# A change to a kernel

A Trainium2 kernel in Tile for eight cores. Each change is traced through the code before it is run; then its result is given, and at the end why.

## The inputs

From the reference program:

~~~python
kernel_name = 'mk_macaron_d1_jaxref_r2_db6366'
~~~

The reference program's inputs, by name, type and shape, before any split over the cores:

~~~text
L0_attn_x: bfloat16 [4, 2048, 512]
L0_attn_norm_w: bfloat16 [512]
L0_attn_W_in: bfloat16 [512, 2048]
L0_attn_conv_w: bfloat16 [1024, 1, 4]
L0_attn_conv_b: bfloat16 [1024]
L0_attn_W_x: bfloat16 [1024, 33]
L0_attn_w_dt: bfloat16 [1024]
L0_attn_b_dt: bfloat16 [1024]
L0_attn_A_log: bfloat16 [1024, 16]
L0_attn_D_param: bfloat16 [1024]
L0_attn_W_out: bfloat16 [1024, 512]
L0_ffn_weight: bfloat16 [512, 512]
L0_ffn_bias: bfloat16 [512]
~~~

## The kernel

This version passes the check below. Lines that stand in the diff are not repeated here, as marked.

~~~python
# ... lines 1 to 3 stand in the diff
    CoreAddress,
    get_dma_mask_from_physical,
    logical_to_physical_core_id,
)
F32 = mybir.dt.float32
BF = mybir.dt.bfloat16
# ... lines 10 to 25 stand in the diff
    return {
        "L0_attn_x": (pair, None, None),
        "L0_attn_conv_w": ("hbm", None, None),
        "L0_attn_conv_b": ("hbm",),
        "L0_attn_W_x": ("hbm", None),
        "L0_attn_w_dt": ("hbm",),
        "L0_attn_b_dt": ("hbm",),
        "L0_attn_A_log": ("hbm", None),
        "L0_attn_D_param": ("hbm",),
    }
def phys(arm, r):
    return logical_to_physical_core_id(arm.logical - arm.logical % 8 + r, arm.node_id_4)
def route(arm, r):
    tgt = phys(arm, r)
    ca = CoreAddress.from_physical(tgt)
    return dict(
        pid=ca.pnc,
        routing_id=ca.rid,
        dma_engine_mask=get_dma_mask_from_physical(int(arm) % 128, tgt),
    )
def n_engines(arm, src, dst):
    return bin(get_dma_mask_from_physical(phys(arm, src), phys(arm, dst))).count("1")
def kernel(tc, ins, outs):
    nc = tc.nc
    out = outs[0]
# ... lines 51 to 97 stand in the diff
        w_in = ins["L0_attn_W_in"]
        for part in range(2):
            SY.dma_start(
                out=win[:, :, part * 512:(part + 1) * 512],
# ... lines 102 to 425 stand in the diff
~~~

## The check

Each version is built for the chip and then run in the instruction-level simulator with its race detector on. The run must end, and the outputs must be finite and agree with the reference within bounds. A version can fail by a data race, a semaphore race, a deadlock, NaN or inf, wrong values, a read of memory that it has not written, or a refusal by the build. The simulator fills memory that was never written with NaN and refuses most reads of bytes that still belong to an earlier tile. Tile gives a tile its slot at its first write; tiles of one tag take their slots in the order in which the code first writes them, while other ready work may be reordered; a deadlock over slots is found when the kernel is built.

## Change 1, to the kernel above

~~~diff
--- before.py
+++ after.py
@@ -1,3 +1,4 @@
+import contextlib
 from concourse import mybir
 import concourse.bass as bass
 from concourse.libnrt import (
@@ -10,16 +11,17 @@
 AF = mybir.ActivationFunctionType
 ALU = mybir.AluOpType
 AX = mybir.AxisListType
+EngineType = mybir.EngineType
 POOL = mybir.EngineType.Pool
 SP = mybir.EngineType.SP
-T = 2048
 DM = 512
 NST = 16
-S = 256
-H = S // 2
-NCH = T // S
-NTB = S // 128
-NTT = H // 128
+SIZES = [256, 512, 512, 512, 256]
+START = [sum(SIZES[:i]) for i in range(len(SIZES))]
+NCH = len(SIZES)
+NA = 10
+DVE_EVERY = 10
+ROUND = 1048576.0
 G8 = [list(range(8))]
 def input_shard_spec():
     pair = ("core_a", "core_b")
@@ -51,47 +53,42 @@
     V, G, ACT, PE, SY = nc.vector, nc.gpsimd, nc.scalar, nc.tensor, nc.sync
     x_in = ins["L0_attn_x"]
     half = SY.partition_id() % 2
-    import contextlib
-    stack = contextlib.ExitStack()
-    with stack:
-        pool = lambda name, bufs, **k: stack.enter_context(
-            tc.tile_pool(name=name, bufs=bufs, **k)
-        )
+    with contextlib.ExitStack() as stack:
+        def pool(name, bufs, **k):
+            return stack.enter_context(tc.tile_pool(name=name, bufs=bufs, **k))
         cst = pool("cst", 1)
-        lnd = pool("lnd", 1)
         w1 = pool("w1", 1)
         w2 = pool("w2", 2)
         w3 = pool("w3", 3)
-        abuf = pool("abuf", 10)
-        psb = pool("psb", 3, space=bass.MemoryType.PSUM)
-        psy = pool("psy", 2, space=bass.MemoryType.PSUM)
-        psg = pool("psg", 3, space=bass.MemoryType.PSUM)
+        w6 = pool("w6", 6)
+        abuf = pool("abuf", NA)
+        cbuf = pool("cbuf", 14)
+        dbuf = pool("dbuf", 10)
+        psb = pool("psb", 2, space=bass.MemoryType.PSUM)
+        psy = pool("psy", 1, space=bass.MemoryType.PSUM)
+        psg = pool("psg", 2, space=bass.MemoryType.PSUM)
         dr = pool("dr", 1, space=bass.MemoryType.DRAM)
-        def gps(dt=F32):
-            return psg.tile([128, 512], F32, name="gps", tag="gps") if dt == F32 else psg.tile(
-                [128, 4, 128], BF, name="gpsb", tag="gps"
+        stack.enter_context(
+            tc.manual_schedule(
+                engines={EngineType.PE, EngineType.DVE, EngineType.Activation, EngineType.Pool, EngineType.SP}
             )
-        ident = cst.tile([128, 128], BF, name="ident")
-        G.memset(ident[:], 1.0)
-        G.affine_select(
-            out=ident[:], in_=ident[:], pattern=[[1, 128]], compare_op=ALU.is_equal,
-            fill=0.0, base=0, channel_multiplier=-1,
         )
-        ones = cst.tile([128, 128], BF, name="ones")
-        G.memset(ones[:], 1.0)
-        ones32 = cst.tile([128, 128], F32, name="ones32")
-        G.memset(ones32[:], 1.0)
-        mhalf = cst.tile([128, 1], F32, name="mhalf")
-        G.memset(mhalf[:], -0.5)
+        def gps():
+            return psg.tile([128, 512], F32, name="gps", tag="gps")
+        def gpsb():
+            return psg.tile([128, 4, 128], BF, name="gpsb", tag="gps")
+        def act_copy(o, i, **k):
+            ACT.activation(o, i, AF.Copy, **k)
+        x_tiles = {}
+        def load_x(c):
+            for i in range(SIZES[c] // 256):
+                xt = w2.tile([128, DM], BF, name="xt", tag=f"xt{i}")
+                off = half * (SIZES[c] // 2) + (START[c] + i * 128)
+                SY.dma_start(out=xt[:], in_=x_in[0, bass.ds(off, 128), :])
+                x_tiles[c, i] = xt
+        load_x(0)
         wtile = cst.tile([128, 4, DM], BF, name="wtile")
         SY.dma_start(out=wtile[:], in_=ins["L0_ffn_weight"][:, :].rearrange("(m p) k -> p m k", p=128))
-        x_tiles = {}
-        def load_x(c):
-            for i in range(NTT):
-                xt = w2.tile([128, DM], BF, name="xt", tag="xt")
-                SY.dma_start(out=xt[:], in_=x_in[0, bass.ds(half * H + (c * S + i * 128), 128), :])
-                x_tiles[c, i] = xt
-        load_x(0)
         fbias = cst.tile([1, DM], BF, name="fbias")
         SY.dma_start(out=fbias[:], in_=ins["L0_ffn_bias"][:].unsqueeze(0))
         win = cst.tile([128, 4, 1024], BF, name="win")
@@ -102,324 +99,486 @@
                 in_=w_in[:, bass.ds(half * 512 + part * 1024, 512)].rearrange("(k p) n -> p k n", p=128),
             )
         vecs = cst.tile([128, 4, 8], BF, name="vecs")
-        for i, nm in enumerate(["conv_b", "w_dt", "b_dt", "D_param", "norm_w"]):
+        for i, nm in enumerate(["norm_w", "conv_b", "w_dt", "b_dt", "D_param"]):
             SY.dma_start(
                 out=vecs[:, :, i:i + 1],
                 in_=ins["L0_attn_" + nm][:].rearrange("(b p o) -> p b o", p=128, o=1),
             )
         cw = cst.tile([128, 4, 4], BF, name="cw")
         SY.dma_start(out=cw[:], in_=ins["L0_attn_conv_w"][:, 0, :].rearrange("(b p) k -> p b k", p=128))
-        wxr = cst.tile([128, 4, 33], BF, name="wxr")
-        SY.dma_start(out=wxr[:], in_=ins["L0_attn_W_x"][:, :].rearrange("(b p) k -> p b k", p=128))
+        wx = cst.tile([128, 4, 33], BF, name="wx")
+        SY.dma_start(out=wx[:], in_=ins["L0_attn_W_x"][:, :].rearrange("(b p) k -> p b k", p=128))
         alog = cst.tile([128, 4, NST], BF, name="alog")
         SY.dma_start(out=alog[:], in_=ins["L0_attn_A_log"][:, :].rearrange("(b p) k -> p b k", p=128))
         wout = cst.tile([128, 8, DM], BF, name="wout")
         SY.dma_start(out=wout[:], in_=ins["L0_attn_W_out"][:, :].rearrange("(b p) k -> p b k", p=128))
-        V.tensor_scalar(fbias[:], fbias[:], 0.5, None, ALU.mult)
+        ident = cst.tile([128, 128], BF, name="ident")
+        G.memset(ident[:], 1.0)
+        G.affine_select(
+            out=ident[:], in_=ident[:], pattern=[[1, 128]], compare_op=ALU.is_equal,
+            fill=0.0, base=0, channel_multiplier=-1,
+        )
+        mhalf = cst.tile([128, 2], F32, name="mhalf")
+        G.memset(mhalf[:], -0.5)
+        ones = cst.tile([1, 128], BF, name="ones")
+        G.memset(ones[:], 1.0)
+        id32 = cst.tile([128, 128], F32, name="id32")
+        G.tensor_copy(id32[:], ident[:])
+        halo = cst.tile([128, 4, 3], BF, name="halo")
+        G.memset(halo[:], 0.0)
+        state = cst.tile([128, NST, 4], F32, name="state")
         vec32 = cst.tile([128, 4, 8], F32, name="vec32")
-        V.tensor_copy(vec32[:, :, 0:5], vecs[:, :, 0:5])
         cw32 = cst.tile([128, 4, 4], F32, name="cw32")
-        V.tensor_copy(cw32[:], cw[:])
+        aneg = cst.tile([128, 4, NST], F32, name="aneg")
+        cdiag = cst.tile([128, 4, 4, 128], BF, name="cdiag")
+        ddiag = cst.tile([128, 4, 128], BF, name="ddiag")
+        wdT = cst.tile([128, 4, DM], BF, name="wdT")
         def vec(i, b):
             return vec32[:, b, i:i + 1]
-        wxp = cst.tile([128, 4, 33], BF, name="wxp")
-        V.memset(wxp[:], 0.0)
-        V.tensor_copy(wxp[:, :, 0:16], wxr[:, :, 17:33])
-        V.tensor_copy(wxp[:, :, 32:33], wxr[:, :, 0:1])
-        aneg = cst.tile([128, 4, NST], F32, name="aneg")
-        ACT.activation(aneg[:], alog[:], AF.Exp)
-        V.tensor_scalar(aneg[:], aneg[:], -1.0, None, ALU.mult)
-        cdiag = cst.tile([128, 4, 4, 128], BF, name="cdiag")
-        ddiag = cst.tile([128, 4, 128], BF, name="ddiag")
-        for b in range(4):
-            for k in range(4):
-                V.tensor_scalar(cdiag[:, b, k, :], ident[:], cw32[:, b, k:k + 1], None, ALU.mult)
-            V.tensor_scalar(ddiag[:, b, :], ident[:], vec(3, b), None, ALU.mult)
-            V.tensor_scalar(win[:, b, :], win[:, b, :], vec(4, b), None, ALU.mult)
-        halo = cst.tile([128, 4, 3], BF, name="halo")
-        V.memset(halo[:], 0.0)
-        state = cst.tile([128, 4, NST], F32, name="state")
-        V.memset(state[:], 0.0)
-        xall = [lnd.tile([128, 2, 4, H], BF, name=f"xall{c}") for c in range(NCH)]
-        yall = [lnd.tile([128, 8, H], BF, name=f"yall{c}") for c in range(NCH)]
-        rland = [lnd.tile([33, S], F32, name=f"rland{c}") for c in range(NCH)]
-        bland = [lnd.tile([128, NTB, NST], F32, name=f"bland{c}") for c in range(NCH)]
-        oland = [dr.tile([8, H, DM], BF, name=f"oland{c}") for c in range(NCH)]
-        cdram = [dr.tile([NST, S], BF, name=f"cdram{c}") for c in range(NCH)]
+        XMAX = max(SIZES) // 2
+        xall = [cst.tile([128, 2, 4, XMAX], BF, name=f"xall{c}") for c in range(2)]
+        yall = [cst.tile([128, 8, SIZES[c] // 2], BF, name=f"yall{c}") for c in range(NCH)]
+        bland = [cst.tile([128, SIZES[c] // 128, 33], F32, name=f"bland{c}") for c in range(NCH)]
+        oland = [dr.tile([8, SIZES[c] // 2, DM], BF, name=f"oland{c}") for c in range(NCH)]
+        cdram = [dr.tile([NST, SIZES[c]], BF, name=f"cdram{c}") for c in range(NCH)]
         cc = stack.enter_context(
             tc.collective(
                 replica_groups=G8,
-                shared_outs=[t[:] for t in xall + yall + rland + bland + oland],
+                shared_outs=[t[:] for t in xall + yall + bland + oland],
                 sems=4 * NCH,
             )
         )
-        def rsqrt(dst, src, eps):
-            G.tensor_scalar(dst, src, eps, None, ALU.add)
-            G.tensor_tensor(dst, dst, mhalf[:], ALU.pow)
-        def stats(src):
-            st = w3.tile([128, 6], F32, name="st", tag="st")
-            V.bn_stats(st[:], src)
-            mv = w3.tile([128, 2], F32, name="mv", tag="mv")
-            V.bn_aggr(mv[:], st[:])
-            r = w3.tile([128, 2], F32, name="rs", tag="rs")
-            rsqrt(r[:, 0:1], mv[:, 1:2], 1e-5)
-            return mv, r
-        def quant(xm, r, eng):
-            x3 = xm.rearrange("p (b k) -> p b k", k=32)
-            sc = w2.tile([128, 3, 16], F32, name="qs", tag="qs")
-            am, s, inv = sc[:, 0, :], sc[:, 1, :], sc[:, 2, :]
-            V.tensor_reduce(am, x3, AX.X, ALU.max, apply_absolute_value=True)
-            if r is not None:
-                V.tensor_scalar(am, am, r, None, ALU.mult)
-            V.tensor_scalar(s, am, 1.0 / 7.5, 1e-30, ALU.mult, ALU.max)
-            V.reciprocal(inv, s)
-            if r is not None:
-                V.tensor_scalar(inv, inv, r, None, ALU.mult)
-            vv = w1.tile([128, 16, 32], F32, name="qv", tag="qv")
-            eng.tensor_tensor(vv[:], x3, inv.unsqueeze(2).to_broadcast([128, 16, 32]), ALU.mult)
-            mm = w1.tile([128, 16, 32], F32, name="qm", tag="qm")
-            ACT.activation(mm[:], vv[:], AF.Abs, scale=1048576.0)
-            eng.tensor_scalar(mm[:], mm[:], 1048576.0, None, ALU.max)
-            eng.tensor_tensor(vv[:], vv[:], mm[:], ALU.add)
-            q = w1.tile([128, 16, 32], BF, name="qq", tag="qq")
-            eng.tensor_tensor(q[:], vv[:], mm[:], ALU.subtract)
-            xd = w2.tile([128, 16, 32], BF, name="xd", tag="xd")
-            eng.tensor_tensor(xd[:], q[:], s.unsqueeze(2).to_broadcast([128, 16, 32]), ALU.mult)
-            return xd[:].rearrange("p b k -> p (b k)")
-        def transpose4(dst, src, evac):
-            p = gps(BF)
-            for k in range(4):
-                PE.transpose(p[:, k, :], src[:, k * 128:(k + 1) * 128], ident[:])
-            evac(dst, p[:])
-        def act_copy(o, i):
-            ACT.activation(o, i, AF.Copy)
-        wdT = cst.tile([128, 4, DM], BF, name="wdT")
-        for m in range(4):
-            xm = w2.tile([128, DM], F32, name="xm", tag="xm")
-            V.tensor_copy(xm[:], wtile[:, m, :])
-            wd = quant(xm[:], None, V)
-            transpose4(
-                wdT[:, :, m * 128:(m + 1) * 128], wd,
-                lambda o, i: ACT.activation(o, i, AF.Copy, scale=0.5),
-            )
-        def ffn(xd, res_bf):
-            xdT = w2.tile([128, 4, 128], BF, name="xdT", tag="xdT")
-            transpose4(xdT[:], xd, act_copy)
-            p = gps()
-            PE.matmul(p[:], ident[:], res_bf, start=True, stop=False)
-            PE.matmul(p[:], ones[0:1, :], fbias[:], start=False, stop=False)
-            for k in range(4):
-                PE.matmul(p[:], xdT[:, k, :], wdT[:, k, :], start=False, stop=(k == 3))
-            return p
-        def centred(src, mv):
-            nm = w3.tile([128, 1], F32, name="nm", tag="nm")
-            V.tensor_scalar(nm[:], mv[:, 0:1], -1.0, None, ALU.mult)
-            xm = w2.tile([128, DM], F32, name="xm", tag="xm")
-            ACT.activation(xm[:], src, AF.Identity, bias=nm[:])
-            return xm
         def send(arms_fn, engines=(POOL,)):
             for arm in tc.SwitchCoreId(list(engines), n=128):
                 arms_fn(arm, arm.logical % 8)
+        def quant_steps(xms, rs, res, vp):
+            n = len(xms)
+            sc = [w2.tile([128, 2, 16], F32, name="qs", tag=f"qs{i}") for i in range(n)]
+            x3 = [x[:].rearrange("p (b k) -> p b k", k=32) for x in xms]
+            for i in range(n):
+                V.tensor_reduce(sc[i][:, 0, :], x3[i], AX.X, ALU.max, apply_absolute_value=True)
+            for i in range(n):
+                V.tensor_scalar(
+                    sc[i][:, 0, :], sc[i][:, 0, :], 1.0 / 7.5 if rs is None else rs[i][1], 1e-30, ALU.mult, ALU.max
+                )
+            for i in range(n):
+                V.reciprocal(sc[i][:, 1, :], sc[i][:, 0, :])
+            if rs is not None:
+                for i in range(n):
+                    V.tensor_scalar(sc[i][:, 1, :], sc[i][:, 1, :], rs[i][0], None, ALU.mult)
+            yield 1
+            aa, qq = [], []
+            for i in range(n):
+                vp.tensor_tensor(x3[i], x3[i], sc[i][:, 1, :].unsqueeze(2).to_broadcast([128, 16, 32]), ALU.mult)
+            yield n
+            for i in range(n):
+                aa.append(w1.tile([128, DM], F32, name="aa", tag=f"aa{i}"))
+                ACT.activation(aa[i][:], xms[i][:], AF.Abs, scale=ROUND)
+            yield 1
+            for i in range(n):
+                V.scalar_tensor_tensor(xms[i][:], aa[i][:], ROUND, xms[i][:], ALU.max, ALU.add)
+            for i in range(n):
+                qq.append(w1.tile([128, DM], BF, name="qq", tag=f"qq{i}"))
+                V.scalar_tensor_tensor(qq[i][:], aa[i][:], ROUND, xms[i][:], ALU.max, ALU.subtract, reverse1=True)
+            yield 1
+            for i in range(n):
+                q3 = qq[i][:].rearrange("p (b k) -> p b k", k=32)
+                vp.tensor_tensor(q3, q3, sc[i][:, 0, :].unsqueeze(2).to_broadcast([128, 16, 32]), ALU.mult)
+                res.append(qq[i])
+            yield n
+        def transpose4(src):
+            p = gpsb()
+            for k in range(4):
+                PE.transpose(p[:, k, :], src[:, k * 128:(k + 1) * 128], ident[:])
+            return p
+        def ln_centre(srcs, xms, rs):
+            n = len(srcs)
+            mv = w2.tile([128, 2, 2], F32, name="mv", tag="mv")
+            for i in range(n):
+                st = w2.tile([128, 6], F32, name="st", tag="st")
+                V.bn_stats(st[:], srcs[i])
+                V.bn_aggr(mv[:, i, :], st[:])
+            nm = w2.tile([128, 2], F32, name="nm", tag="nm")
+            V.tensor_scalar(nm[:, 0:n], mv[:, 0:n, 0], -1.0, None, ALU.mult)
+            yield 0
+            r = w2.tile([128, 2, 2], F32, name="rr", tag="rr")
+            G.tensor_scalar(r[:, 0, 0:n], mv[:, 0:n, 1], 1e-5, 1.0, ALU.add, ALU.mult)
+            G.tensor_tensor(r[:, 0, 0:n], r[:, 0, 0:n], mhalf[:, 0:n], ALU.pow)
+            G.tensor_scalar(r[:, 1, 0:n], r[:, 0, 0:n], 1.0 / 7.5, 0.0, ALU.mult, ALU.add)
+            for i in range(n):
+                xm = w1.tile([128, DM], F32, name="xm", tag=f"xm{i}")
+                ACT.activation(xm[:], srcs[i], AF.Identity, bias=nm[:, i:i + 1])
+                xms.append(xm)
+                rs.append((r[:, 0, i:i + 1], r[:, 1, i:i + 1]))
+            yield 2
+        def ffn_steps(xds, residuals, consume):
+            n = len(xds)
+            for i in range(n):
+                p = transpose4(xds[i])
+                yield 1
+                xdT = w1.tile([128, 4, 128], BF, name="xdT", tag=f"xdT{i}")
+                act_copy(xdT[:], p[:])
+                yield 1
+                p = gps()
+                PE.matmul(p[:], ident[:], residuals[i], start=True, stop=False)
+                PE.matmul(p[:], ones[:], fbias[:], start=False, stop=False)
+                for k in range(4):
+                    PE.matmul(p[:], xdT[:, k, :], wdT[:, k, :], start=False, stop=(k == 3))
+                yield 1
+                consume(i, p)
+                yield 0
+        def drain(gen):
+            for _ in gen:
+                pass
         bases = {}
-        st8 = {}
-        def pro1(c, eng):
+        ch_of = {}
+        ctl = dict(block=False, ahead=lambda: 99)
+        def front(c, vp, need):
+            S = SIZES[c]
+            H = S // 2
+            NT, NTB = H // 128, S // 128
+            xts = [x_tiles.pop((c, i)) for i in range(NT)]
+            xms, rs, xds = [], [], []
+            yield from ln_centre([t[:] for t in xts], xms, rs)
+            if c == 0:
+                yield from weights()
+            yield from quant_steps(xms, rs, xds, vp)
+            x1s = []
+            def keep(i, p):
+                x1 = w1.tile([128, DM], BF, name="x1", tag=f"x1{i}")
+                act_copy(x1[:], p[:])
+                x1s.append(x1)
+            yield from ffn_steps(xds, [t[:] for t in xts], keep)
+            mv = w2.tile([128, 2, 2], F32, name="mv2", tag="mv2")
+            for i in range(NT):
+                st = w2.tile([128, 6], F32, name="st", tag="st")
+                V.bn_stats(st[:], x1s[i][:])
+                V.bn_aggr(mv[:, i, :], st[:])
+            yield 0
+            r = w2.tile([128, 2, 2], F32, name="r2", tag="r2")
+            f = w2.tile([128, 2, 4], F32, name="f2", tag="f2")
+            for i in range(NT):
+                G.tensor_scalar(r[:, i, 0:1], mv[:, i, 1:2], 1e-5, 1.0, ALU.add, ALU.mult)
+                G.tensor_scalar(r[:, i, 1:2], mv[:, i, 1:2], 1.0 + 1e-6, 1e-11, ALU.mult, ALU.add)
+                G.tensor_tensor(r[:, i, :], r[:, i, :], mhalf[:], ALU.pow)
+            yield 1
+            for i in range(NT):
+                V.tensor_scalar(f[:, i, 0:2], r[:, i, :], mv[:, i, 0:1], -1.0, ALU.mult, ALU.mult)
+                V.tensor_scalar(f[:, i, 2:3], r[:, i, 0:1], 1.0, None, ALU.add)
+            yield 0
+            xns = []
+            for i in range(NT):
+                xn = w1.tile([128, DM], BF, name="xn", tag=f"xn{i}")
+                ACT.activation(xn[:], x1s[i][:], AF.Identity, scale=r[:, i, 1:2], bias=f[:, i, 1:2])
+                xns.append(xn)
+            yield 1
+            xnT = w1.tile([128, 4, H], BF, name="xnT", tag="xnT")
+            for i in range(NT):
+                p = transpose4(xns[i][:])
+                base = w3.tile([128, DM], BF, name="base", tag=f"base{i}")
+                ACT.activation(base[:], x1s[i][:], AF.Identity, scale=f[:, i, 2:3], bias=f[:, i, 0:1])
+                bases[c, i] = base
+                act_copy(xnT[:, :, i * 128:(i + 1) * 128], p[:])
+                yield 1
             sem = cc.sems[4 * c]
-            xnT = w2.tile([128, 4, H], BF, name="xnT", tag="xnT")
-            for i in range(NTT):
-                xt = x_tiles.pop((c, i))
-                mv, r = stats(xt[:])
-                xm = centred(xt[:], mv)
-                xd = quant(xm[:], r[:, 0:1], eng)
-                p = ffn(xd, xt[:])
-                mv2, r2 = stats(p[:])
-                f = w3.tile([128, 5], F32, name="lnf", tag="lnf")
-                V.scalar_tensor_tensor(f[:, 0:1], r2[:, 0:1], mv2[:, 1:2], r2[:, 0:1], ALU.mult, ALU.mult)
-                rsqrt(f[:, 1:2], f[:, 0:1], 1e-6)
-                V.tensor_scalar(f[:, 2:3], f[:, 1:2], r2[:, 0:1], None, ALU.mult)
-                V.tensor_scalar(f[:, 3:4], mv2[:, 0:1], f[:, 2:3], -1.0, ALU.mult, ALU.mult)
-                V.tensor_scalar(f[:, 4:5], mv2[:, 0:1], r2[:, 0:1], -1.0, ALU.mult, ALU.mult)
-                V.tensor_scalar(r2[:, 1:2], r2[:, 0:1], 1.0, None, ALU.add)
-                xn = w2.tile([128, DM], BF, name="xn", tag="xn")
-                ACT.activation(xn[:], p[:], AF.Identity, scale=f[:, 2:3], bias=f[:, 3:4])
-                base = w3.tile([128, DM], BF, name="base", tag=f"base{i}")
-                ACT.activation(base[:], p[:], AF.Identity, scale=r2[:, 1:2], bias=f[:, 4:5])
-                bases[c, i] = base
-                transpose4(xnT[:, :, i * 128:(i + 1) * 128], xn[:], act_copy)
-            def go(arm, r):
-                for tgt in (r, r ^ 1):
-                    cc.remote_dma(xall[c][:, r % 2], xnT[:], remote_sem=sem, **route(arm, tgt))
+            land = xall[c % 2]
+            def go(arm, rk):
+                for tgt in (rk, rk ^ 1):
+                    for k in range(1 if H == XMAX else 4):
+                        if H == XMAX:
+                            d, s = land[:, rk % 2], xnT[:]
+                        else:
+                            d, s = land[:, rk % 2, k, 0:H], xnT[:, k, :]
+                        cc.remote_dma(d, s, remote_sem=sem, **route(arm, tgt))
             send(go)
-            cc.wait_inc(sem, 32, acquire=[xall[c][:]])
-            if c + 1 < NCH:
-                load_x(c + 1)
-        def pro2(c):
-            xp = w2.tile([128, 4, S + 3], BF, name="xp", tag="xp")
+            cc.wait_inc(sem, 32 * (1 if H == XMAX else 4), acquire=[land[:]])
+            yield 4
+            xp = w1.tile([128, 4, S + 3], BF, name="xp", tag="xp")
             G.tensor_copy(xp[:, :, 0:3], halo[:])
-            xc = w2.tile([128, 4, S], BF, name="xc", tag="xc")
+            xc = w1.tile([128, 4, S], BF, name="xc", tag="xc")
             sz = w2.tile([128, 4, S], BF, name="sz", tag="sz")
             def proj(col):
                 p = gps()
-                for hh in range(2):
-                    for k in range(4):
-                        PE.matmul(
-                            p[:, hh * H:(hh + 1) * H], win[:, k, col:col + 128], xall[c][:, hh, k, :],
-                            start=(k == 0 and hh == 0), stop=(k == 3), skip_group_check=True,
-                        )
+                for k in range(4):
+                    PE.matmul(p[:, 0:S], win[:, k, col:col + 128], land[:, :, k, 0:H], start=(k == 0), stop=(k == 3))
                 return p
             for b in range(4):
                 p = proj(b * 128)
+                yield 1
                 act_copy(xp[:, b, 3:3 + S], p[:, 0:S])
             G.tensor_copy(halo[:], xp[:, :, S:S + 3])
+            while ctl["ahead"]() < need:
+                yield 1
+            ctl["block"] = True
             for b in range(4):
                 p = gps()
                 for k in range(4):
                     PE.matmul(p[:, 0:S], cdiag[:, b, k, :], xp[:, b, k:k + S], start=(k == 0), stop=(k == 3))
-                ACT.activation(xc[:, b, :], p[:, 0:S], AF.Silu, bias=vec(0, b))
+                ACT.activation(xc[:, b, :], p[:, 0:S], AF.Silu, bias=vec(1, b))
+                yield 1
             for b in range(4):
                 p = proj(512 + b * 128)
                 ACT.activation(sz[:, b, :], p[:, 0:S], AF.Silu)
-            st8[c] = dict(xc=xc, sz=sz)
-        def pro3(c):
-            d = st8[c]
-            xc = d["xc"]
-            sem = cc.sems[4 * c + 1]
-            pr = gps()
-            for b in range(4):
-                PE.matmul(pr[0:33, 0:S], wxp[:, b, :], xc[:, b, :], start=(b == 0), stop=(b == 3))
-            prow = w2.tile([33, S], F32, name="prow", tag="prow")
-            act_copy(prow[:], pr[0:33, 0:S])
+                yield 1
+            ctl["block"] = False
             pt = gps()
             for tb in range(NTB):
                 for b in range(4):
                     PE.matmul(
-                        pt[:, tb * 16:(tb + 1) * 16], xc[:, b, tb * 128:(tb + 1) * 128], wxr[:, b, 1:17],
+                        pt[:, tb * 33:(tb + 1) * 33], xc[:, b, tb * 128:(tb + 1) * 128], wx[:, b, :],
                         start=(b == 0 and tb == 0), stop=(b == 3), skip_group_check=True,
                     )
-            pbt = w2.tile([128, NTB, NST], F32, name="pbt", tag="pbt")
-            act_copy(pbt[:].rearrange("p a b -> p (a b)"), pt[:, 0:NTB * 16])
-            def go(arm, r):
-                rt = route(arm, r ^ 1)
-                cc.remote_dma(rland[c][:], prow[:], remote_sem=sem, **rt)
-                cc.remote_dma(bland[c][:], pbt[:], remote_sem=sem, **rt)
-            send(go)
-            cc.wait_inc(sem, 32, acquire=[rland[c][:], bland[c][:]])
-            crow = w2.tile([NST, S], BF, name="crow", tag="crow")
-            V.tensor_tensor(crow[:], prow[0:NST, :], rland[c][0:NST, :], ALU.add)
+            yield 1
+            par = w1.tile([128, NTB, 33], F32, name="par", tag="par")
+            act_copy(par[:].rearrange("p a b -> p (a b)"), pt[:, 0:NTB * 33])
+            sem2 = cc.sems[4 * c + 1]
+            def go2(arm, rk):
+                cc.remote_dma(bland[c][:], par[:], remote_sem=sem2, **route(arm, rk ^ 1))
+            send(go2)
+            cc.wait_inc(sem2, 16, acquire=[bland[c][:]], block_collective=(c + 2 < NCH))
+            yield 4
+            bs = w2.tile([128, NTB, 33], F32, name="bs", tag="bs")
+            V.tensor_tensor(bs[:], par[:], bland[c][:], ALU.add)
+            cbf = w1.tile([128, NTB, NST], BF, name="cbf", tag="cbf")
+            V.tensor_copy(cbf[:], bs[:, :, 17:33])
+            yield 1
+            pc = gps()
+            for tb in range(NTB):
+                PE.matmul(pc[0:NST, tb * 128:(tb + 1) * 128], cbf[:, tb, :], ident[:], start=True, stop=True,
+                          skip_group_check=True)
+            pd = gps()
+            for tb in range(NTB):
+                PE.matmul(pd[:, tb * 128:(tb + 1) * 128], bs[:, tb, 0:1].to_broadcast([128, 128]), id32[:],
+                          start=True, stop=True, skip_group_check=True)
+            yield 1
+            crow = w1.tile([NST, S], BF, name="crow", tag="crow")
+            act_copy(crow[:], pc[0:NST, 0:S])
             SY.dma_start(out=cdram[c][:], in_=crow[:])
-            cb = w2.tile([128, NST, S], BF, name="cb", tag="cb")
-            SY.dma_start(
-                out=cb[:].rearrange("p n s -> p (n s)"),
-                in_=cdram[c][:].rearrange("n s -> (n s)").partition_broadcast(128),
-            )
-            bs = w2.tile([128, NTB, NST], F32, name="bs", tag="bs")
-            V.tensor_tensor(bs[:], pbt[:], bland[c][:], ALU.add)
-            dgs = []
+            d = dict(xc=xc, sz=sz, bs=bs, cb=[], dg=[])
+            ch_of[c] = d
+            for n in range(4):
+                feed(c, n)
+            while not ctl.get("exps_done", lambda: True)():
+                yield 1
+            while ctl["ahead"]() < 5 and c > 0:
+                break
+            dt = w1.tile([128, 4, S], F32, name="dt", tag="dt")
+            u = w1.tile([128, 4, S], BF, name="u", tag="u")
+            for b in range(4):
+                ACT.activation(dt[:, b, :], pd[:, 0:S], AF.Softplus, scale=vec(2, b), bias=vec(3, b))
+            d["dt"] = dt
+            d["ready"] = True
+            uT = w2.tile([128, NTB, 4, 128], BF, name="uT", tag="uT")
+            for b in range(4):
+                (V if b < 2 or c == 0 else G).tensor_tensor(u[:, b, :], dt[:, b, :], xc[:, b, :], ALU.mult)
+            yield 1
             for tb in range(NTB):
-                dg = w2.tile([128, NST, 128], BF, name="dg", tag=f"dg{tb}")
-                G.affine_select(
-                    out=dg[:], in_=bs[:, tb, :].unsqueeze(2).to_broadcast([128, NST, 128]),
-                    pattern=[[0, NST], [1, 128]], compare_op=ALU.is_equal, fill=0.0, base=0,
-                    channel_multiplier=-1,
-                )
-                dgs.append(dg)
-            pd = gps()
-            PE.matmul(pd[:, 0:S], ones32[32:33, :], prow[32:33, :], start=True, stop=False)
-            PE.matmul(pd[:, 0:S], ones32[32:33, :], rland[c][32:33, :], start=False, stop=True)
-            dt = w2.tile([128, 4, S], F32, name="dt", tag="dt")
-            u = w1.tile([128, 4, S], BF, name="u", tag="u")
-            for b in range(4):
-                ACT.activation(dt[:, b, :], pd[:, 0:S], AF.Softplus, scale=vec(1, b), bias=vec(2, b))
-            for b in range(4):
-                V.tensor_tensor(u[:, b, :], dt[:, b, :], xc[:, b, :], ALU.mult)
-            uT = w2.tile([128, NTB, 4, 128], BF, name="uT", tag="uT")
-            for tb in range(NTB):
-                p = gps(BF)
+                p = gpsb()
                 for b in range(4):
                     PE.transpose(p[:, b, :], u[:, b, tb * 128:(tb + 1) * 128], ident[:])
                 act_copy(uT[:, tb], p[:])
-            d.update(cb=cb, dgs=dgs, dt=dt, uT=uT)
-            d["y"] = w2.tile([128, 2, 4, H], BF, name="y", tag="y")
-        def scan(c, b):
-            d = st8[c]
-            py = psy.tile([128, S], F32, name="py", tag="py")
-            PE.matmul(py[:], ddiag[:, b, :], d["xc"][:, b, :], start=True, stop=False)
-            h = w2.tile([128, NST, S], BF, name="h", tag="h")
-            for g in range(4):
-                for n in range(4 * g, 4 * g + 4):
-                    a = abuf.tile([128, S], F32, name="a", tag="a")
-                    ACT.activation(a[:], d["dt"][:, b, :], AF.Exp, scale=aneg[:, b, n:n + 1])
-                    pb = psb.tile([128, S], F32, name="pb", tag="pb")
-                    for tb in range(NTB):
-                        PE.matmul(
-                            pb[:, tb * 128:(tb + 1) * 128], d["uT"][:, tb, b, :], d["dgs"][tb][:, n, :],
-                            start=(tb == 0), stop=True, skip_group_check=True,
-                        )
-                    V.tensor_tensor_scan(h[:, n, :], a[:], pb[:], state[:, b, n:n + 1], ALU.mult, ALU.add)
-                ch = w3.tile([128, 4, S], BF, name="ch", tag="ch")
-                G.tensor_tensor(ch[:], h[:, 4 * g:4 * g + 4, :], d["cb"][:, 4 * g:4 * g + 4, :], ALU.mult)
-                for i in range(4):
-                    PE.matmul(py[:], ident[:], ch[:, i, :], start=False, stop=(g == 3 and i == 3))
-            V.tensor_copy(state[:, b, :], h[:, :, S - 1])
-            for hh in range(2):
-                V.tensor_tensor(
-                    d["y"][:, hh, b, :], py[:, hh * H:(hh + 1) * H], d["sz"][:, b, hh * H:(hh + 1) * H], ALU.mult
-                )
-        def exch_y(c):
-            d = st8[c]
+            d["uT"] = uT
+            d["y"] = w1.tile([128, 2, 4, H], BF, name="y", tag="y")
+            yield 0
+        def feed(c, n):
+            S = SIZES[c]
+            NTB = S // 128
+            d = ch_of[c]
+            cb = cbuf.tile([128, S], BF, name="cb", tag="cb")
+            SY.dma_start(out=cb[:], in_=cdram[c][n, :].partition_broadcast(128))
+            d["cb"].append(cb)
+            dg = dbuf.tile([128, NTB, 128], BF, name="dg", tag="dg")
+            G.affine_select(
+                out=dg[:], in_=d["bs"][:, :, 1 + n:2 + n].to_broadcast([128, NTB, 128]),
+                pattern=[[0, NTB], [1, 128]], compare_op=ALU.is_equal, fill=0.0, base=0, channel_multiplier=-1,
+            )
+            d["dg"].append(dg)
+        def weights():
+            V.tensor_scalar(fbias[:], fbias[:], 0.5, None, ALU.mult)
+            for m0 in (0, 2):
+                xms, wds = [], []
+                for m in (m0, m0 + 1):
+                    xm = w1.tile([128, DM], F32, name="xm", tag=f"wm{m % 2}")
+                    act_copy(xm[:], wtile[:, m, :])
+                    xms.append(xm)
+                yield from quant_steps(xms, None, wds, V)
+                for m in (m0, m0 + 1):
+                    p = transpose4(wds[m % 2][:])
+                    act_copy(wdT[:, :, m * 128:(m + 1) * 128], p[:], scale=0.5)
+            V.tensor_copy(vec32[:, :, 0:5], vecs[:, :, 0:5])
+            V.tensor_copy(cw32[:], cw[:])
+            for b in range(4):
+                V.tensor_scalar(win[:, b, :], win[:, b, :], vec(0, b), None, ALU.mult)
+            ACT.activation(aneg[:], alog[:], AF.Exp)
+            G.tensor_scalar(aneg[:], aneg[:], -1.0, 0.0, ALU.mult, ALU.add)
+            for b in range(4):
+                for k in range(4):
+                    G.tensor_scalar(cdiag[:, b, k, :], ident[:], cw32[:, b, k:k + 1], 1.0, ALU.mult, ALU.mult)
+                G.tensor_scalar(ddiag[:, b, :], ident[:], vec(4, b), 1.0, ALU.mult, ALU.mult)
+        def back(c, vp):
+            S = SIZES[c]
+            H = S // 2
+            NT = H // 128
+            d = ch_of[c]
             sem = cc.sems[4 * c + 2]
-            def go(arm, r):
-                j = r % 2
-                for tgt in (r, r ^ 1):
-                    cc.remote_dma(
-                        yall[c][:, 4 * j:4 * j + 4], d["y"][:, tgt % 2], remote_sem=sem, **route(arm, tgt)
-                    )
+            def go(arm, rk):
+                j = rk % 2
+                for tgt in (rk, rk ^ 1):
+                    cc.remote_dma(yall[c][:, 4 * j:4 * j + 4], d["y"][:, tgt % 2], remote_sem=sem, **route(arm, tgt))
             send(go)
             cc.wait_inc(sem, 32, acquire=[yall[c][:]])
-        def epi(c, eng):
-            sem = cc.sems[4 * c + 3]
-            outs_t = []
-            for i in range(NTT):
+            yield 4
+            x2s, xms, rs, xds, ots = [], [], [], [], []
+            for i in range(NT):
                 p = gps()
                 PE.matmul(p[:], ident[:], bases.pop((c, i))[:], start=True, stop=False)
                 for k in range(8):
                     PE.matmul(p[:], yall[c][:, k, i * 128:(i + 1) * 128], wout[:, k, :], start=False, stop=(k == 7))
-                mv, r = stats(p[:])
-                xm = centred(p[:], mv)
-                x2 = w2.tile([128, DM], BF, name="x2", tag="x2")
+                yield 1
+                x2 = w1.tile([128, DM], BF, name="x2", tag=f"x2{i}")
                 act_copy(x2[:], p[:])
-                xd = quant(xm[:], r[:, 0:1], eng)
-                po = ffn(xd, x2[:])
-                ot = w2.tile([128, DM], BF, name="ot", tag=f"ot{i}")
-                act_copy(ot[:], po[:])
-                outs_t.append(ot)
-            def go(arm, r):
-                for i in range(NTT):
-                    cc.remote_dma(
-                        oland[c][r, i * 128:(i + 1) * 128, :], outs_t[i][:], remote_sem=sem, **route(arm, 0)
-                    )
-                if r == 0:
-                    cc.wait_inc(sem, NTT * sum(n_engines(arm, q, 0) for q in range(8)), acquire=[oland[c][:]])
+                x2s.append(x2)
+            yield 1
+            yield from ln_centre([x[:] for x in x2s], xms, rs)
+            yield from quant_steps(xms, rs, xds, vp)
+            def keep(i, p):
+                ot = w1.tile([128, DM], BF, name="ot", tag=f"ot{i}")
+                act_copy(ot[:], p[:])
+                ots.append(ot)
+            yield from ffn_steps(xds, [x[:] for x in x2s], keep)
+            yield 1
+            sem = cc.sems[4 * c + 3]
+            def go2(arm, rk):
+                for i in range(NT):
+                    cc.remote_dma(oland[c][rk, i * 128:(i + 1) * 128, :], ots[i][:], remote_sem=sem, **route(arm, 0))
+                if rk == 0:
+                    cc.wait_inc(sem, NT * sum(n_engines(arm, q, 0) for q in range(8)), acquire=[oland[c][:]])
                     SY.dma_start(
-                        out=out[:, c * S:(c + 1) * S, :].rearrange("b t f -> b (t f)"),
+                        out=out[:, START[c]:START[c] + S, :].rearrange("b t f -> b (t f)"),
                         in_=oland[c][:].rearrange("(b j) t f -> b (j t f)", j=2),
                     )
-            send(go, (POOL, SP))
-        pro1(0, V)
-        pro2(0)
-        pro3(0)
-        for c in range(NCH):
-            nxt = c + 1 < NCH
-            scan(c, 0)
-            if nxt:
-                pro1(c + 1, G)
-            scan(c, 1)
-            if c > 0:
-                epi(c - 1, G)
-            if nxt:
-                pro2(c + 1)
-            scan(c, 2)
-            if nxt:
-                pro3(c + 1)
-            scan(c, 3)
-            exch_y(c)
-        epi(NCH - 1, V)
+            send(go2, (POOL, SP))
+            yield 0
+        units = [(c, n, b) for c in range(NCH) for n in range(NST) for b in range(4)]
+        NU = len(units)
+        a_of, pb_of, ch_t, h4 = {}, {}, {}, {}
+        py = {}
+        pos = dict(a=0, bx=0, ys=0)
+        def emit_exp(k):
+            c, n, b = units[k]
+            S = SIZES[c]
+            a = abuf.tile([128, S], F32, name="a", tag="a")
+            ACT.activation(a[:], ch_of[c]["dt"][:, b, :], AF.Exp, scale=aneg[:, b, n:n + 1])
+            a_of[k] = a
+        def emit_bx(k):
+            c, n, b = units[k]
+            S = SIZES[c]
+            pb = psb.tile([128, 512], F32, name="pb", tag="pb")
+            for tb in range(S // 128):
+                PE.matmul(
+                    pb[:, tb * 128:(tb + 1) * 128], ch_of[c]["uT"][:, tb, b, :], ch_of[c]["dg"][n][:, tb, :],
+                    start=(tb == 0), stop=True, skip_group_check=True,
+                )
+            pb_of[k] = pb
+        def emit_scan(k):
+            c, n, b = units[k]
+            S = SIZES[c]
+            if b == 0:
+                h4[c, n] = w3.tile([128, 4, S], BF, name="h4", tag="h4")
+            h = h4[c, n]
+            init = 0.0 if c == 0 else state[:, n, b:b + 1]
+            V.tensor_tensor_scan(h[:, b, :], a_of.pop(k)[:], pb_of.pop(k)[:, 0:S], init, ALU.mult, ALU.add)
+            if b == 3 and c + 1 < NCH:
+                V.tensor_copy(state[:, n, :], h[:, :, S - 1])
+        def emit_cmul(k):
+            c, n, b = units[k]
+            S = SIZES[c]
+            ch = w6.tile([128, S], BF, name="ch", tag="ch")
+            eng = V if k % DVE_EVERY == 0 else G
+            eng.tensor_tensor(ch[:], h4[c, n][:, b, :], ch_of[c]["cb"][n][:], ALU.mult)
+            ch_t[k] = ch
+        def emit_ysum(k):
+            c, n, b = units[k]
+            S = SIZES[c]
+            if n == 0:
+                py[c, b] = psy.tile([128, 512], F32, name="py", tag=f"py{b}")
+                PE.matmul(py[c, b][:, 0:S], ddiag[:, b, :], ch_of[c]["xc"][:, b, :], start=True, stop=False)
+            PE.matmul(py[c, b][:, 0:S], ident[:], ch_t.pop(k)[:], start=False, stop=(n == NST - 1))
+        def emit_gate(c, b):
+            S = SIZES[c]
+            H = S // 2
+            d = ch_of[c]
+            V.tensor_tensor(
+                d["y"][:, :, b, :], py.pop((c, b))[:, 0:S].rearrange("p (h t) -> p h t", h=2),
+                d["sz"][:, b, :].rearrange("p (h t) -> p h t", h=2), ALU.mult,
+            )
+        class Task:
+            def __init__(self, gen):
+                self.gen, self.wait, self.done = gen, 0, False
+            def step(self):
+                while not self.done:
+                    if self.wait > 0:
+                        self.wait -= 1
+                        return
+                    try:
+                        self.wait = next(self.gen)
+                    except StopIteration:
+                        self.done = True
+        drain(front(0, V, 0))
+        if NCH > 1:
+            load_x(1)
+        LAG = 4
+        tasks = []
+        fronts = {}
+        k_now = [0]
+        ctl["ahead"] = lambda: pos["a"] - k_now[0]
+        cur_need = [0]
+        ctl["exps_done"] = lambda: pos["a"] >= cur_need[0]
+        for k in range(NU + LAG + 3):
+            k_now[0] = k
+            kk = k % 64
+            c = k // 64
+            if kk == 0 and c < NCH:
+                cur_need[0] = 64 * (c + 1)
+                if c + 1 < NCH:
+                    fronts[c + 1] = Task(front(c + 1, G, NA - 2))
+            if k < NU:
+                if kk == 0 and c > 0:
+                    while not fronts[c].done:
+                        fronts[c].step()
+                lim = 0
+                while pos["a"] < min(NU, k + NA - 1) and lim < (2 if pos["a"] > k else 9):
+                    if ctl["block"] and pos["a"] > k:
+                        break
+                    if "dt" not in ch_of.get(units[pos["a"]][0], {}):
+                        break
+                    emit_exp(pos["a"])
+                    pos["a"] += 1
+                    lim += 1
+                while pos["bx"] < min(NU, k + 2):
+                    if "uT" not in ch_of.get(units[pos["bx"]][0], {}):
+                        break
+                    emit_bx(pos["bx"])
+                    pos["bx"] += 1
+                emit_scan(k)
+                if units[k][2] == 0 and units[k][1] + 4 < NST:
+                    feed(c, units[k][1] + 4)
+            if 0 <= k - 1 < NU:
+                emit_cmul(k - 1)
+            if 0 <= k - LAG < NU:
+                emit_ysum(k - LAG)
+            if 0 <= k - LAG - 1 < NU:
+                cg, ng, bg = units[k - LAG - 1]
+                if ng == NST - 1:
+                    emit_gate(cg, bg)
+                    if bg == 3:
+                        tasks.append(Task(back(cg, G if cg + 1 < NCH else V)))
+            if c + 1 in fronts:
+                fronts[c + 1].step()
+                if kk == 40 and c + 2 < NCH:
+                    load_x(c + 2)
+            for t in tasks:
+                t.step()
+        for t in tasks:
+            while not t.done:
+                t.step()
~~~

### Trace

1. The hunks in order.
 - Imports and constants: `contextlib`, `EngineType`; `SIZES = [256, 512, 512, 512, 256]`, `START`, `NCH = 5`, `NA = 10`.
 - Pools: `psb` 2, `psy` 1, `psg` 2, new `w6`, `cbuf` 14, `dbuf` 10; `tc.manual_schedule` over five engines; `load_x` with `xt{i}` tags.
 - Constants: `vecs` reordered, `wx` replaces `wxp`, `id32`, `state` as `[128, NST, 4]`; `xall` only two tiles, `bland` with 33 columns, no `rland`.
 - `quant_steps`, `ln_centre`, `ffn_steps`, `front`, `weights`, `back`: generators with yields; `feed`, a plain function.
 - Scan by units `(c, n, b)`, with `emit_*`, `Task` and the main loop.

2. Space. PSUM: `psb` 2, `py0..py3` 4, `psg` 2 make 8 banks, exactly all. SBUF per partition: `cst` about 59.7 KB, `w1` 52.9, `w2` 22.5, `w3` 18.4, `w6` 6.1, `abuf` 20.5, `cbuf` 14.3, `dbuf` 10.2: about 204,700 bytes. The Trainium skill gives about 208 KiB usable (212,992), so about 8 KB is left, more than the padding of small tiles takes.

3. Do the generator loops end in Python? `exps_done` needs `pos["a"] >= cur_need[0]`, and `cur_need` is raised at `kk == 0` before `while not fronts[c].done`. If front(c) were still waiting there, the loop would never end. Yields for a 512 chunk, front started at kk=0: `ln_centre` 2, quant 7 (kk=9), ffn 6 (kk=15), 1+1, transposes 2 (kk=19), exchange 4 (kk=23), proj 4 (kk=27), eight blocked steps (kk=35), 1, 4, 1, 1 (kk=42). Exps run at most nine ahead: at kk=27 the lead is 9, so `ahead() < need` (8) is false. During the block the lead falls to about 1, then gains one per step, and is 9 again near kk=44. `pos["a"]` reaches 64(c+1) at kk=55. The front then emits `dt`, and `uT` at kk=56. It is done eight units before the next kk=0. Front(4) is shorter. Front(0) has `ahead` 99 and no `exps_done`, so it drains.

4. Can a slot wait point to a later instruction on an in-order queue?
 - `abuf` 10: `pos["a"] < k + 9` keeps units k to k+8, nine tiles.
 - `psb` 2: units k and k+1; the older one was read by scan k-1, already issued.
 - `w6` 6: `emit_cmul(k-1)` precedes `emit_ysum(k-4)`, four tiles live.
 - `dbuf` 10: at kk=42 dg 10..14 plus four of the next chunk, nine. The twentieth, dg15, replaces dg9, read before kk=40. `cbuf` 14 is wider.
 - `py{b}`: gate of (c,15,b) at unit+5, first write of the next `py` at unit+8.

5. `psg` has two slots; `pc` and `pd` take both at kk=41, and `pd` is held until the softplus at kk=55. Does `back` need one then? It is created at kk=4: wait to kk=8, matmuls at 8 and 9, LN at 11, quant from 13, ffn from 20, send at 27. It is finished before kk=41. In kk 8 to 26 both generators hold at most one tile at a time: `p = proj(b * 128)`, yield, `act_copy` is one, and in `ffn_steps` each `p` is copied before the next. That closes it.

6. Single-buffer tags shared by front and back: `xm{i}`, `aa{i}`, `qq{i}`, `xdT{i}`. Front reads `xm` last at kk=6; back writes it at kk=11. Front reads `qq1` last at kk=12; back writes at kk=17. Front's `xdT1` is read at kk=14; back's first is kk=21. No interleave. `dt` is one slot: the new write comes after the last exp of the old chunk, by `exps_done`. `xc`: old readers end at unit 7, new write at kk=27. `base{i}` keeps at most two chunks of three. `sz`, `uT` and `bs` keep two of two.

7. `xall[c % 2]` is reused by chunk c+2, and a partner writes it remotely. What tells the partner that the reads of chunk c are finished? The reads are `proj` of chunk c, both halves of `win`, before `pt` on TensorE. The Trainium skill says matmuls start and complete in program order. `par` copies `pt`, `go2` sends `par`, and the partner's `cc.wait_inc(sem2, 16, ..., block_collective=(c + 2 < NCH))` holds later collectives, as the name states. It is True for c = 0, 1, 2; the reusing sends are those of chunks 2, 3, 4, which need the waits of exactly chunks 0, 1, 2. The self-write is ordered too: Pool's own `go2` of chunk c already waited for `par`. Only the exact meaning of `block_collective` stays unprinted.

8. Semaphore counts. The passing code awaits 32 for two senders, so 16 each. With H=256: one transfer per target, 32. With H=128: four per target, 32*4 = 128, and the code has `32 * (1 if H == XMAX else 4)`. `sem2`: one sender, 16. `oland`: `NT * sum(n_engines...)`. Each has its own `cc.sems` index, 4 per chunk, with one wait. After each own send comes the wait, so the pair cannot wait in a circle.

9. Values. `vec` indices: 0 norm_w for `win`, 1 conv_b for Silu, 2 and 3 in Softplus, 4 in `ddiag`; all match the new list. `wx` columns: 0 dt, 1..16 B, 17..32 C; `bs[:, :, 1 + n:2 + n]` and `17:33` agree. `pc` is `cbf.T @ ident`, the C rows. `pd` is a broadcast column times `id32`, so dt on every partition. The second norm was (var/(var+eps)+1e-6)^-.5 times (var+eps)^-.5, which is (var(1+1e-6)+1e-11)^-.5, as written. Quantisation: `max(aa, ROUND)` is added to `xms`, then `reverse1=True` turns the subtraction round; the same rounding.

10. PSUM flags. `pt` starts only at tb=0, b=0; the other column groups meet clear bits and overwrite, as the Trainium skill says of one `first_mm` per bank and disjoint columns. `pb` likewise. In `pc` and `pd` each `start=True` clears bits, but each block is a single matmul, so no sum is lost. Each `py` has its own bank across interleaved units.

11. Unwritten reads. `state` has no memset, but chunk 0 uses `init = 0.0` and writes `state[:, n, :]` at b=3 with all four columns before chunk 1 reads them. For H=128 `proj` reads `0:H`, what the remote writes filled. `mv` and `nm` are read over `0:n` only. Pool touches no PSUM: `bs`, `h4`, `cb` and `u` are in SBUF, and `emit_gate` is on VectorE with one PSUM input.

12. Weighing. No fault was found on any schedule. The riskiest new access is the remote write into the reused `xall[c % 2]`; `block_collective=(c + 2 < NCH)` with the `par` chain closes it. Second comes the `pd` slot held for thirteen units, closed by the end of `back` at kk=27. The forecast is a pass, with doubt left for the manual schedule's unprinted details.

Verdict before the run: it passes the check (chance of passing: 77 in 100).

### Result

The version passed the check.

## Why change 1 passed

A near version deadlocked:

~~~text
concourse.bass_interp.DeadlockException: Deadlock detected!
Tile qq_244 (needed by I-245, InstTensorScalarPtr from kernel.py::182) is waiting for a slot of tag 'qq0' of pool 'w1' (bufs=1); all of that tag's slots are held by qq_220.
If the tiles on a line above must be live at the same time, raise bufs= for their tag or give some of them another tag.
Core 0, ins I-247, InstTensorScalarPtr from kernel.py::182 deadlocked waiting for instruction I-245, InstTensorScalarPtr from kernel.py::182 to start in instruction I-247
Core 0, ins I-248, InstTensorTensor from kernel.py::186 deadlocked waiting for instruction I-245, InstTensorScalarPtr from kernel.py::182 to complete in instruction I-248
[cut]
~~~

From that version to this one:

~~~diff
--- before.py
+++ after.py
@@ -241,7 +241,7 @@
             xms, rs, xds = [], [], []
             yield from ln_centre([t[:] for t in xts], xms, rs)
-            yield from quant_steps(xms, rs, xds, vp)
             if c == 0:
                 yield from weights()
+            yield from quant_steps(xms, rs, xds, vp)
             x1s = []
             def keep(i, p):
~~~

The easiest place to break is the start of `front(0)`, where two users of `quant_steps` share the single-buffer tag `qq0` of `w1`. `front(0)` has one tile, so its own quantisation fills `qq0`, and the last reader is `transpose4(xds[i])` in `ffn_steps`. `weights()` fills `qq0` and `qq1` twice and transposes each pair into `wdT` before the next.

In this version `yield from weights()` stands before `yield from quant_steps(xms, rs, xds, vp)`. Every `qq0` tile therefore has its readers written before the next tile's first write, so the slot is free when needed. `weights()` keeps its inputs in `wm0` and `wm1`, so the live `xm0` of `ln_centre` is not in its way.

The near version swaps the two lines. Its message says `qq_244` waits for tag `qq0`, held by `qq_220`. I-247 comes from the same line and writes a second tile, while `front(0)` quantises only one, so `qq_244` is the first tile of `weights()`. Its holder `qq_220` is the front's tile, since each pair of `weights()` is transposed before the next is filled. The transpose that would release `qq_220` is coded after `weights()`, behind TensorE transposes that need the blocked tile. I-247 waits for I-245 to start, I-248 for it to complete. The rule comes from the message and the check's text: with `bufs=1`, the earlier tile must be released before the next first write.

On a chip. No chip run of this version is shown, and a pass in the simulator leaves that open.

The trace in hindsight. Steps 3 to 7 carried the pass: the loops end, and slots and `xall` reuse are ordered. Step 6 compared tags "shared by front and back", and omitted `weights()`, which also uses `qq{i}` and `aa{i}`; the pair that deadlocked in the near version was therefore not examined. Step 12 is false: "the `pd` slot held for thirteen units" should be fourteen, from kk=41 to kk=55 by step 5's own figures.

Step 7 left the meaning of `block_collective` open. With it True, `cc.wait_inc` runs as a Pool wait that holds the collective's later sends, so the step's reading stands. The pass shows that the build accepts the space and the slot order. The schedule under `manual_schedule` rested on unprinted builder behaviour, which this run bears out for this kernel only.

To carry over. When a helper with single-buffer tags is called by two generators in one in-order schedule, check that the last reader of the first call's tile is written before the second call's first write of that tag, one-time setup calls included.
